# A change to a kernel

A Trainium2 kernel in raw Bass. Each change is traced through the code before it is run; then its result is given, and at the end why.

## The inputs

From the reference program:

~~~python
kernel_name = 'mk_adaln_attn_ffn_d1_seqx_r8_2bda4a'
~~~

The reference program's inputs, by name, type and shape:

~~~text
x: float32 [64, 32, 512]
cond_128: float32 [64, 128]
fside_S_0: float32 [32]
L0_cond_W0: float32 [128, 128]
L0_cond_b0: float32 [128]
L0_cond_W1: float32 [128, 128]
L0_cond_b1: float32 [128]
L0_cond_W2: float32 [128, 8]
L0_cond_b2: float32 [8]
L0_cond_weight: float32 [8, 32, 32, 1]
L0_cond_bias_k: float32 [8, 32]
L0_attn_Wq: float32 [512, 4096]
L0_attn_bq: float32 [4096]
L0_attn_Wk: float32 [512, 4096]
L0_attn_bk: float32 [4096]
L0_attn_Wv: float32 [512, 4096]
L0_attn_bv: float32 [4096]
L0_attn_Wo: float32 [4096, 512]
L0_attn_bo: float32 [512]
L0_attn_gq: float32 [4096]
L0_attn_gk: float32 [4096]
L0_cond2_weight: float32 [32, 8, 9]
L0_cond2_c_weight: float32 [32, 128]
L0_ffn_qweight_t: int8 [512, 512]
L0_ffn_wscale: float32 [512]
L0_ffn_bias: float32 [512]
~~~

## The kernel

This version passes the check below. Parts that the changes do not touch are left out, as marked.

~~~python
from contextlib import ExitStack
import numpy as np
import concourse.bass as bass
from concourse import mybir
BATCH, SEQ, DM = 64, 32, 512
ROWS = BATCH * SEQ
P = 128
QUADS = P // SEQ
GROUPS = ROWS // P
HALVES = 2
HG = GROUPS // HALVES
HROWS = HG * P
CHUNK = 512
CHUNKS = HROWS // CHUNK
HEADS, HD = 32, 128
INNER = HEADS * HD
KT = DM // P
PAIRS = HEADS // 2
PIECE = 2 * KT * HD
NEXP = 8
# ... lines 21 to 24 left out
XW = DM + 2 * PAD
EPS = 1e-6
SCALE = float(HD) ** -0.5
# ... lines 28 to 31 left out
for _name, _n in (("cT", BATCH), ("cTq", BATCH), ("w0", HD), ("w1", HD), ("b0", 1), ("b1", 1), ("w2", NEXP),
                  ("b2", NEXP), ("mix", 2 * SEQ * NEXP), ("ccw", SEQ), ("fside", 1), ("convw", TSETS * SEQ),
                  ("bq", HEADS), ("bk", HEADS), ("bv", HEADS), ("gq", HEADS), ("gk", HEADS)):
    PACK[_name] = slice(_at, _at + _n)
    _at += _n
PACK_COLS = _at
UNITS = PAIRS * HG
PROJ = 4 * HEADS
PIECES = HEADS + 2 * PAIRS
def program(nc, x, pack, rowc, wqk, wv, wo, qw, out):
# ... lines 42 to 46 left out
    x1d = nc.dram_tensor("x1_scratch", (ROWS, DM), f32).ap()
    ctx = ExitStack()
    with ctx:
        def sb(name, shape, dt, stack=ctx):
            return stack.enter_context(nc.sbuf_tensor(name, shape, dt))
        def sem(name):
            return ctx.enter_context(nc.semaphore(name))
        cst = sb("cst", [P, PACK_COLS], f32)
        rows = sb("rows", [P, 3, DM], f32)
        ones = sb("ones", [P, P], f32)
        hc = sb("hc", [P, 5, HEADS], f32)
        hcur = [sb(f"hcur{i}", [P, 5], f32) for i in range(2)]
# ... lines 59 to 64 stand in the diff
            return cst[:, PACK[name]]
        attn = ExitStack()
        hTh = sb("hTh", [P, KT, HROWS], f32r, attn)
        hTl = sb("hTl", [P, KT, HROWS], f32r, attn)
        sc = sb("sc", [P, HEADS * HG * SEQ], f32, attn)
        xin = sc[:, 0:HG * DM]
        prod = sc[:, HG * DM:HG * DM + 4 * 2 * SEQ * NEXP]
        raw = [sb(f"raw{i}", [P, PIECE], f32, attn) for i in range(2)]
        w1h = [sb(f"w1h{i}", [P, PIECE], f32r, attn) for i in range(2)]
        w1l = [sb(f"w1l{i}", [P, PIECE], f32r, attn) for i in range(2)]
# ... lines 75 to 78 left out
        acc = sb("acc", [P, 2, HROWS], f32, attn)
        mean = sb("mean", [P, HG * SEQ + HG], f32, attn)
        rr = sb("rr", [P, HG, SEQ], f32, attn)
        bd = sb("bd", [P, HG, P], f32, attn)
        bdb = sb("bdb", [P, HG, P], f32, attn)
        phase = ExitStack()
        qk = [[sb(f"{n}T{i}", [P, HROWS], f32, phase) for i in range(2)] for n in "qk"]
        sq = [sb(f"sq{i}", [P, CHUNK], f32, phase) for i in range(4)]
        phase.close()
# ... lines 88 to 100 stand in the diff
        smr = sb("smr", [P, 2 * HG], f32, phase)
        phase.close()
        attn.close()
        ffn = ExitStack()
        SL = 4
        xim = [sb(f"xim{i}", [P, QUADS, XW], f32, ffn) for i in range(SL)]
        xg = [sb(f"xg{i}", [P, DM], f32, ffn) for i in range(SL)]
        qwi = sb("qwi", [P, KT, DM], i8, ffn)
        qwb = sb("qwb", [P, KT, DM], bf16, ffn)
# ... lines 110 to 114 left out
        qT = [sb(f"qTr{i}", [P, KT, P], bf16, ffn) for i in range(2)]
        st = [sb(f"st{i}", [P, 4], f32, ffn) for i in range(SL)]
        zz = [sb(f"zz{i}", [P, DM], f32, ffn) for i in range(2)]
        zo = [sb(f"zo{i}", [P, DM], f32, ffn) for i in range(SL)]
        ffn.close()
        ps = ctx.enter_context(nc.psum_tensor("ps", [P, 8, 512], f32))
        s_cst = sem("s_cst")
        s_rows = sem("s_rows")
        s_x = sem("s_x")
        s_raw = [sem("s_raw0"), sem("s_raw1")]
        s_cut = sem("s_cut")
        s_split = sem("s_split")
# ... lines 127 to 132 stand in the diff
        s_att = sem("s_att")
        s_atx = sem("s_atx")
        s_mp = sem("s_mp")
        s_mix = sem("s_mix")
        s_bd = sem("s_bd")
        s_ht = sem("s_ht")
# ... lines 139 to 141 left out
        s_proj = sem("s_proj")
        s_pev = sem("s_pev")
        s_acc = sem("s_acc")
        s_sc = sem("s_sc")
        s_sev = sem("s_sev")
        s_tot = sem("s_tot")
        s_mean = sem("s_mean")
# ... lines 149 to 151 left out
        s_pt = sem("s_pt")
        s_v = sem("s_v")
        s_vev = sem("s_vev")
        s_pv = sem("s_pv")
        s_oh = sem("s_oh")
        s_ol = sem("s_ol")
        s_y = sem("s_y")
        s_ya = sem("s_ya")
        s_x1 = sem("s_x1")
        s_qw = sem("s_qw")
# ... lines 162 to 167 stand in the diff
        s_tr = sem("s_tr")
        s_qT = sem("s_qT")
        s_d = sem("s_d")
        s_xb = sem("s_xb")
# ... lines 172 to 199 stand in the diff
        @block.sync
        def _(sp):
            sp.dma_start(cst[:], pack).then_inc(s_cst, 16)
            xr = x.rearrange("(h g p) n -> h p g n", h=HALVES, p=P)
            x1r = x1d.rearrange("(h g p) n -> h p g n", h=HALVES, p=P)
            xo = xin.rearrange("p (g n) -> p g n", g=HG)
            for h in range(HALVES):
                if h:
                    sp.wait_ge(s_pt, h * PAIRS)
                sp.dma_start(xo, xr[h]).then_inc(s_x, 16)
                for s in range(2):
                    if h:
                        sp.wait_ge(s_split, h * PIECES + s - 1)
                    sp.dma_start(raw[s][:], wqk[s]).then_inc(s_raw[s], 16)
                if h:
                    sp.wait_ge(s_ya, h * UNITS)
                    sp.dma_start(x1r[h - 1], yacc[:]).then_inc(s_x1, 16)
                with sp.Fori(1, HEADS // 2) as i:
                    for s in range(2):
                        sp.wait_ge(s_split, 2 * i + (h * PIECES + s - 1))
                        sp.dma_start(raw[s][:], wqk[bass.ds(2 * i + s, 1)].rearrange("a p n -> p (a n)")
                                     ).then_inc(s_raw[s], 16)
                with sp.Fori(0, PAIRS) as i:
                    for s, w in ((0, wv), (1, wo)):
# ... lines 224 to 253 stand in the diff
        def _(pool):
            pool.dma_start(rows[:], rowc).then_inc(s_rows, 16)
            nc.gpsimd.memset(ones[:], 1.0).then_inc(s_init, 1)
# ... lines 257 to 272 stand in the diff
                              w1h[s], w1l[s])
                def pair(i, s, used):
                    n = h * (PIECES // 2) + HEADS // 2 + 2 * i + s + 1
# ... lines 276 to 286 stand in the diff
                nc.gpsimd.memset(xim[s][:, :, 0:PAD], 0.0)
                last = nc.gpsimd.memset(xim[s][:, :, DM:XW], 0.0)
            last.then_inc(s_fin, 1)
            pool.wait_ge(s_init, 4)
            nc.gpsimd.affine_select(out=ident[:], in_=ident[:], compare_op=ALU.not_equal, fill=1.0, base=0,
# ... lines 292 to 298 stand in the diff
            mm = nc.tensor.matmul
            pe.wait_ge(s_cst, 16)
            mm(ps[:, 4, 0:BATCH], c_("w0"), c_("cT"), start=True, stop=True).then_inc(s_mlp, 1)
            for q in range(QUADS):
                last = mm(ps[32 * q:32 * q + 32, 7, 0:GROUPS], c_("ccw"),
                          c_("cTq")[:, q * GROUPS:(q + 1) * GROUPS], start=True, stop=True,
                          tile_position=(0, 32 * q))
            last.then_inc(s_mlp, 1)
# ... lines 307 to 318 stand in the diff
                    if not first:
                        pe.wait_ge(s_pev, h * PROJ + 4 * i + m - 3)
                    c = m % 2
                    for kt in range(KT):
                        w = slice((m // 2) * KT * HD + kt * HD, (m // 2) * KT * HD + (kt + 1) * HD)
                        for j, (a, b) in enumerate(((w1h, hTh), (w1l, hTh), (w1h, hTl))):
                            last = mm(ps[:, m, :], a[s][:, w], b[:, kt, c * CHUNK:(c + 1) * CHUNK],
                                      start=kt == 0 and j == 0, stop=kt == KT - 1 and j == 2)
                    last.then_inc(s_proj, 1)
            def scores(h, i, s, first):
                pe.wait_ge(s_pev, h * PROJ + 4 * i + 4)
                if not first:
                    pe.wait_ge(s_sev, h * HEADS + i - 1)
                for g in range(HG):
                    for q in range(QUADS):
                        r = slice(g * P + 32 * q, g * P + 32 * q + 32)
# ... lines 335 to 347 stand in the diff
                       start=True, stop=False)
                    for g in range(4):
                        last = mm(ps[:, t % 4, g * P:(g + 1) * P],
                                  xin[:, (4 * c + g) * DM + kt * P:(4 * c + g) * DM + (kt + 1) * P],
# ... lines 352 to 358 stand in the diff
                proj(h, 2, 0, False)
                scores(h, 1, 1, True)
                with pe.Fori(1, HEADS // 2 - 1) as i:
                    proj(h, 2 * i + 1, 1, False)
                    scores(h, 2 * i, 0, False)
                    proj(h, 2 * i + 2, 0, False)
                    scores(h, 2 * i + 1, 1, False)
                proj(h, HEADS - 1, 1, False)
                scores(h, HEADS - 2, 0, False)
# ... lines 368 to 412 stand in the diff
                                          b[s][:, hh * DM:(hh + 1) * DM], start=hh == 0 and j == 0,
                                          stop=hh == 1 and j == 2)
                        last.then_inc(s_y, 1)
                run_units(pe, step)
# ... lines 417 to 423 stand in the diff
                        for q in range(QUADS):
                            last = mm(ps[32 * q:32 * q + 32, k % SL, :],
                                      c_("convw")[:, t * SEQ:(t + 1) * SEQ],
                                      xim[k % SL][:, q, t * TPAR:t * TPAR + DM], start=t == 0,
                                      stop=t == TSETS - 1, tile_position=(0, 32 * q))
                    last.then_inc(s_cv, 1)
                v = k - 2
                if there(i, v):
# ... lines 432 to 435 left out
                        pe.wait_ge(s_fin, 2)
                    for kt in range(KT):
                        last = nc.tensor.transpose(ps[:, 4 + v % 2, 0:256].bitcast(bf16)[:, kt * P:(kt + 1) * P],
                                                   qb[v % 2][:, kt * P:(kt + 1) * P], ident[:])
                    last.then_inc(s_tr, 1)
# ... lines 441 to 454 stand in the diff
            fn = nc.scalar.activation
            act.wait_ge(s_mlp, 1)
            fn(gel1[:], ps[:, 4, 0:BATCH], ACT.Gelu, bias=c_("b0")).then_inc(s_gel, 1)
            act.wait_ge(s_mlp, 3)
# ... lines 459 to 473 stand in the diff
                       ).then_inc(s_hth, 1)
                def evac(i, s, j, first):
                    n = 2 * i + s
                    fn(hcur[s][:], hc[:, :, bass.ds(n, 1)].rearrange("p a o -> p (a o)"), ACT.Copy).then_inc(s_hc, 1)
                    act.wait_ge(s_hc, h * HEADS + n + 1)
                    bq, bk, _, g, gb = (hcur[s][:, j:j + 1] for j in range(5))
                    for m in range(4):
                        c = slice((m % 2) * CHUNK, (m % 2 + 1) * CHUNK)
                        act.wait_ge(s_proj, h * PROJ + 4 * n + m + 1)
                        if not first:
                            act.wait_ge(s_acc, h * PROJ + 4 * n + m - 3)
                        fn(sq[m][:], ps[:, m, :], ACT.Square, bias=bq if m < 2 else bk)
                        if j and m == 0:
                            act.wait_ge(s_sc, h * HEADS + n - 1)
                        if m < 2:
                            fn(qk[0][s][:, c], ps[:, m, :], ACT.Identity, bias=gb, scale=g).then_inc(s_pev, 1)
                        else:
                            fn(qk[1][s][:, c], ps[:, m, :], ACT.Identity, bias=bk).then_inc(s_pev, 1)
# ... lines 492 to 494 left out
                with act.Fori(1, HEADS // 2) as i:
                    evac(i, 0, 1, False)
                    evac(i, 1, 1, False)
                act.wait_ge(s_mean, 3 * h + 2)
                fn(mean[:], mean[:], ACT.Sqrt).then_inc(s_sqrt, 1)
                def exps(i, n):
# ... lines 501 to 531 stand in the diff
                    act.wait_ge(s_cv, n + 1)
                    if k >= 2:
                        act.wait_ge(s_q, 6 * n - 6)
                    fn(yc[k % 2][:], ps[:, k % SL, :], ACT.Identity, bias=convb[:, bass.ds(n, 1)]
                       ).then_inc(s_yc, 1)
                v = k - 2
                if there(i, v):
                    act.wait_ge(s_tr, SL * i + v + 1)
                    if v >= 2:
# ... lines 541 to 547 stand in the diff
            red = nc.vector.tensor_reduce
            dve.wait_ge(s_cst, 16)
            nc.vector.tensor_copy(hc[:, 0:3, :].rearrange("p a n -> p (a n)"),
                                  cst[:, PACK["bq"].start:PACK["bv"].stop])
            tt(hc[:, 3, :], c_("gq"), c_("gk"), ALU.mult).then_inc(s_gs, 1)
            dve.wait_ge(s_gs, 1)
            tt(hc[:, 4, :], hc[:, 3, :], c_("bq"), ALU.mult).then_inc(s_gs, 1)
# ... lines 555 to 562 stand in the diff
            tt(att[:], ps[:, 6, 0:GROUPS * NEXP].rearrange("p (g e) -> p g e", e=NEXP),
               c_("b2").rearrange("p (o e) -> p o e", o=1).to_broadcast([P, GROUPS, NEXP]), ALU.add
               ).then_inc(s_att, 1)
            dve.wait_ge(s_att, 1)
            red(amt[:, 0:GROUPS], att[:], AX, ALU.max).then_inc(s_att, 1)
            dve.wait_ge(s_att, 2)
            tt(att[:], att[:], a3, ALU.subtract).then_inc(s_att, 1)
            dve.wait_ge(s_atx, 1)
            red(amt[:, GROUPS:], att[:], AX, ALU.add).then_inc(s_att, 1)
            dve.wait_ge(s_att, 4)
            nc.vector.reciprocal(amt[:, GROUPS:], amt[:, GROUPS:]).then_inc(s_att, 1)
# ... lines 574 to 580 stand in the diff
                tt(pr, c_("mix").rearrange("p (o m e) -> p o m e", o=1, e=NEXP).to_broadcast([P, 4, 2 * SEQ, NEXP]),
                   att[:, 4 * c:4 * c + 4, :].rearrange("p g (o e) -> p g o e", o=1
                                                        ).to_broadcast([P, 4, 2 * SEQ, NEXP]),
# ... lines 584 to 599 stand in the diff
                        dve.wait_ge(s_pev, h * PROJ + 4 * n + m + 1)
                        if first:
                            nc.vector.tensor_copy(a, sq[m][:]).then_inc(s_acc, 1)
                        else:
                            dve.wait_ge(s_acc, h * PROJ + 4 * n + m - 3)
                            tt(a, a, sq[m][:], ALU.add).then_inc(s_acc, 1)
                def score_out(n, s):
                    dve.wait_ge(s_sc, h * HEADS + n + 1)
                    ts(sc[:, bass.ds(n * HG * SEQ, HG * SEQ)], ps[:, S0 + s, 0:HG * SEQ], 1.0, None, ALU.mult
                       ).then_inc(s_sev, 1)
                squares(0, True)
                with dve.Fori(0, HEADS // 2 - 1) as i:
# ... lines 612 to 615 left out
                squares(HEADS - 1, False)
                score_out(HEADS - 2, 0)
                score_out(HEADS - 1, 1)
                dve.wait_ge(s_tot, h + 1)
                mk = mean[:, 0:HG * SEQ].rearrange("p (g j) -> p g j", j=SEQ)
                for c in range(CHUNKS):
# ... lines 622 to 630 stand in the diff
                stt(rr[:], mk, SCALE,
                    mean[:, HG * SEQ:].rearrange("p (g o) -> p g o", o=1).to_broadcast([P, HG, SEQ]),
                    ALU.mult, ALU.mult).then_inc(s_mean, 1)
                dve.wait_ge(s_mean, 3 * h + 3)
                def softmax(i, n, part):
# ... lines 636 to 642 stand in the diff
                           rr[:].rearrange("p (o g) j -> p o (g j)", o=1).to_broadcast([P, 2, HG * SEQ]), ALU.mult
                           ).then_inc(s_sm, 1)
                    elif part == 1:
                        dve.wait_ge(s_sm, b + 1)
                        red(smx[:], sma[:], AX, ALU.max).then_inc(s_sm, 1)
                    elif part == 2:
                        dve.wait_ge(s_sm, b + 2)
                        tt(sma[:], sma[:], smx[:].rearrange("p (g o) -> p g o", o=1).to_broadcast(wide),
                           ALU.subtract).then_inc(s_sm, 1)
                    elif part == 4:
                        dve.wait_ge(s_exp, h * PAIRS + 2 * i + n + 1)
                        red(smr[:], smb[:], AX, ALU.add).then_inc(s_sm, 1)
                    elif part == 5:
                        dve.wait_ge(s_sm, b + 4)
                        nc.vector.reciprocal(smr[:], smr[:]).then_inc(s_sm, 1)
                        dve.wait_ge(s_sm, b + 5)
                        tt(sma[:], smb[:], smr[:].rearrange("p (g o) -> p g o", o=1).to_broadcast(wide),
# ... lines 660 to 683 stand in the diff
                        softmax(i, k // HG + 1, k % HG)
                run_units(dve, step)
            def group(i, k):
                if there(i, k):
                    n = SL * i + k
# ... lines 689 to 693 left out
                    ts(guarded, am, 1.0 / QMAX, 1e-12, ALU.mult, ALU.max).then_inc(s_q, 1)
                    ts(isc, am, 1.0 / QMAX, None, ALU.mult)
# ... lines 696 to 698 left out
                    ts(b[:], a[:], inv, QMAX, ALU.mult, ALU.min).then_inc(s_q, 1)
                    dve.wait_ge(s_q, 6 * n + 4)
                    ts(qr[k % 2][:], b[:], -QMAX, ROUND, ALU.max, ALU.add).then_inc(s_q, 1)
# ... lines 702 to 704 left out
                    ts(qb[k % 2][:], qr[k % 2][:], -ROUND, None, ALU.add).then_inc(s_q, 1)
                w = k - 3
                if there(i, w):
                    n = SL * i + w
                    dve.wait_ge(s_d, n + 1)
                    stt(zz[w % 2][:], ps[:, 6 + w % 2, :], st[w % SL][:, 3:4], rows[:, 1, :], ALU.mult, ALU.mult
# ... lines 711 to 717 stand in the diff
def kernel(x, cond_128, fside_S_0, L0_cond_W0, L0_cond_b0, L0_cond_W1, L0_cond_b1, L0_cond_W2, L0_cond_b2,
           L0_cond_weight, L0_cond_bias_k, L0_attn_Wq, L0_attn_bq, L0_attn_Wk, L0_attn_bk, L0_attn_Wv, L0_attn_bv,
           L0_attn_Wo, L0_attn_bo, L0_attn_gq, L0_attn_gk, L0_cond2_weight, L0_cond2_c_weight, L0_ffn_qweight_t,
           L0_ffn_wscale, L0_ffn_bias):
    import concourse.bacc as bacc
# ... lines 723 to 727 left out
    a[:, PACK["cTq"]] = c.reshape(GROUPS, QUADS, CD).transpose(2, 1, 0).reshape(CD, BATCH)
# ... lines 729 to 732 left out
    a[:, PACK["w2"]] = L0_cond_W2
    a[:, PACK["b2"]] = np.asarray(L0_cond_b2)[None, :]
    mix = np.zeros((SEQ, 2 * SEQ, NEXP), f)
    mix[:, 0:SEQ] = np.asarray(L0_cond_weight)[..., 0].transpose(2, 1, 0)
    mix[0, SEQ:] = np.asarray(L0_cond_bias_k).T
    a[:, PACK["mix"]] = np.tile(mix.reshape(SEQ, -1), (QUADS, 1))
    a[:, PACK["ccw"]] = np.asarray(L0_cond2_c_weight).T
    a[:, PACK["fside"]] = np.tile(np.asarray(fside_S_0), QUADS)[:, None]
    w = np.asarray(L0_cond2_weight)
    per = w.shape[1]
    conv = np.zeros((TPAR, SEQ, TSETS, SEQ), f)
    for t in range(TAPS):
        for o in range(SEQ):
# ... lines 746 to 748 left out
    for n, v in (("bq", L0_attn_bq), ("bk", L0_attn_bk), ("bv", L0_attn_bv), ("gq", L0_attn_gq), ("gk", L0_attn_gk)):
        a[:, PACK[n]] = np.asarray(v).reshape(HEADS, HD).T
    rowc = np.ascontiguousarray(np.broadcast_to(
        np.stack([np.asarray(v) for v in (L0_attn_bo, L0_ffn_wscale, L0_ffn_bias)])[None], (P, 3, DM)))
    wqk = np.stack([np.asarray(v).reshape(KT, P, HEADS, HD).transpose(2, 1, 0, 3) for v in (L0_attn_Wq, L0_attn_Wk)],
                   axis=2).reshape(HEADS, P, PIECE)
    wv = np.asarray(L0_attn_Wv).reshape(KT, P, PAIRS, 2 * HD).transpose(2, 1, 0, 3).reshape(PAIRS, P, PIECE)
    wo = np.asarray(L0_attn_Wo).reshape(PAIRS, 2, HD, DM).transpose(0, 2, 1, 3).reshape(PAIRS, P, PIECE)
    qw = np.ascontiguousarray(np.asarray(L0_ffn_qweight_t).reshape(KT, P, DM).transpose(1, 0, 2)).view(np.int32)
    arrays = {"x": np.asarray(x).reshape(ROWS, DM), "pack": a, "rowc": rowc, "wqk": wqk, "wv": wv, "wo": wo,
              "qw": qw.reshape(P, KT * DM // 4)}
# ... lines 760 to 766 left out
    return r.results[0]["out"].reshape(BATCH, SEQ, DM)
~~~

## The check

Each version is built for the chip and then run in the instruction-level simulator with its race detector on. The run must end, and the outputs must be finite and agree with the reference within bounds. A version can fail by a data race, a semaphore race, a deadlock, NaN or inf, wrong values, a read of memory that it has not written, or a refusal by the build. The simulator fills memory that was never written with NaN and refuses most reads of bytes that still belong to an earlier tile. The race detector takes semaphore waits and drains, with what follows from them, as order. Queue order serves between TensorE's matmuls and transposes, except in the row-tile case below; on another engine it does not order a compute instruction's write after an earlier compute instruction's read, whatever the distance. It also counts as data races, when nothing orders them, two engines on one PSUM bank and 32-partition quadrant, reads included; two matmuls from different row tiles of one tiling mode into one bank and quadrant; and two Pool instructions in which different Q7 cores both read or both write the same 16 partitions, the cores being counted from each operand's start partition. A wait on an engine's compute instruction covers its earlier compute instructions. Most reads of SBUF or PSUM bytes last written under another tensor's name are refused, padding included.

## Change 1, to the kernel above

~~~diff
--- before.py
+++ after.py
@@ -59,6 +59,7 @@
         convb = sb("convb", [P, GROUPS], f32)
         att = sb("att", [P, GROUPS, NEXP], f32)
         amt = sb("amt", [P, 2 * GROUPS], f32)
+        bvp = [sb(f"bvp{i}", [P, 2], f32) for i in range(2)]
         mixT = sb("mixT", [P, GROUPS, 2 * SEQ], f32)
         yacc = sb("yacc", [P, HG, DM], f32)
         def c_(name):
@@ -88,13 +89,13 @@
         phase = ExitStack()
         gel1 = sb("gel1", [P, BATCH], f32, phase)
         gel2 = sb("gel2", [P, BATCH], f32, phase)
-        gel2r = sb("gel2r", [P, BATCH, SEQ], f32, phase)
+        gw = sb("gw", [P, BATCH, NEXP], f32, phase)
         phase.close()
         phase = ExitStack()
-        vt = [sb(f"vt{i}", [P, 2 * HD], f32, phase) for i in range(2)]
+        vt = [sb(f"vt{i}", [P, 2 * HD], f32, phase) for i in range(4)]
         oh = [sb(f"oh{i}", [P, 2, P], f32r, phase) for i in range(2)]
         ol = [sb(f"ol{i}", [P, 2, P], f32r, phase) for i in range(2)]
-        pt = [sb(f"pt{i}", [P, 2, HG, SEQ], f32, phase) for i in range(2)]
+        pt = [sb(f"pt{i}", [P, 2, HG, P], f32, phase) for i in range(2)]
         sma = sb("sma", [P, 2 * HG, SEQ], f32, phase)
         smb = sb("smb", [P, 2 * HG, SEQ], f32, phase)
         smx = sb("smx", [P, 2 * HG], f32, phase)
@@ -127,6 +128,7 @@
         s_init = sem("s_init")
         s_gs = sem("s_gs")
         s_hc = sem("s_hc")
+        s_bv = sem("s_bv")
         s_mlp = sem("s_mlp")
         s_gel = sem("s_gel")
         s_rep = sem("s_rep")
@@ -162,6 +164,8 @@
         s_fin = sem("s_fin")
         s_qwb = sem("s_qwb")
         s_xim = [sem(f"s_xim{i}") for i in range(SL)]
+        s_xg = [sem(f"s_xg{i}") for i in range(SL)]
+        s_ptz = sem("s_ptz")
         s_cv = sem("s_cv")
         s_yc = sem("s_yc")
         s_q = sem("s_q")
@@ -172,28 +176,29 @@
         s_z = sem("s_z")
         s_zo = sem("s_zo")
         s_out = [sem(f"s_out{i}") for i in range(SL)]
-        V0, Y0, S0, O0 = 0, 2, 4, 4
+        VB, Y0, S0, O0 = (0, 1, 6, 7), 2, 4, 4
         def rnd(t):
             return t.bitcast(f32)
-        LOOPS = PAIRS // 2 - 1
+        FILL, TURN = 6, 2 * HG
+        TURNS = PAIRS // 2 - 1
         def run_units(eng, step):
-            for k in range(3):
+            for k in range(FILL):
                 step(0, k)
-            with eng.Fori(0, LOOPS) as i:
-                for k in range(3, 2 * HG + 3):
+            with eng.Fori(0, TURNS) as i:
+                for k in range(FILL, FILL + TURN):
                     step(i, k)
-            for k in range(3, 2 * HG + 2):
-                step(LOOPS, k)
+            for k in range(FILL, TURN + 4):
+                step(TURNS, k)
         def live(i, k):
-            return k >= 0 and not (isinstance(i, int) and 16 * i + k >= UNITS)
+            return k >= 0 and not (isinstance(i, int) and TURN * i + k >= UNITS)
         def run_groups(eng, step):
-            for k in range(SL):
+            for k in range(2 * SL - 1):
                 step(0, k)
-            with eng.Fori(0, GROUPS // SL - 1) as i:
-                for k in range(SL, 2 * SL):
+            with eng.Fori(0, GROUPS // SL - 2) as i:
+                for k in range(2 * SL - 1, 3 * SL - 1):
                     step(i, k)
-            for k in range(SL, 2 * SL - 1):
-                step(GROUPS // SL - 1, k)
+            for k in range(2 * SL - 1, 3 * SL - 1):
+                step(GROUPS // SL - 2, k)
         def there(i, k):
             return k >= 0 and not (isinstance(i, int) and SL * i + k >= GROUPS)
         block = ctx.enter_context(nc.Block())
@@ -224,30 +229,22 @@
                         sp.wait_ge(s_split, 2 * i + (h * PIECES + HEADS + s - 1))
                         sp.dma_start(raw[s][:], w[bass.ds(i, 1)].rearrange("a p n -> p (a n)")
                                      ).then_inc(s_raw[s], 16)
-            sp.wait_ge(s_ya, HALVES * UNITS)
-            sp.dma_start(x1r[HALVES - 1], yacc[:]).then_inc(s_x1, 16)
-            rowg = x1d.rearrange("(g p) n -> g p n", p=P)
             chan = x1d.rearrange("(g q i) n -> g i q n", q=QUADS, i=SEQ)
-            outg = out.rearrange("(g p) n -> g p n", p=P)
             def load(g, s):
                 for t in range(TPAR):
                     sp.dma_start(xim[s][32 * t:32 * t + 32, :, PAD - t:PAD - t + DM],
                                  chan[bass.ds(g, 1)].rearrange("a i q n -> i (a q) n")).then_inc(s_xim[s], 16)
-                sp.dma_start(xg[s][:], rowg[bass.ds(g, 1)].rearrange("a p n -> p (a n)")).then_inc(s_xim[s], 16)
             sp.wait_ge(s_fin, 1)
-            sp.wait_ge(s_x1, 16 * HALVES)
+            sp.wait_ge(s_x1, 16)
             for s in range(SL):
                 load(s, s)
+            sp.wait_ge(s_ya, HALVES * UNITS)
+            sp.dma_start(x1r[HALVES - 1], yacc[:]).then_inc(s_x1, 16)
+            sp.wait_ge(s_x1, 16 * HALVES)
             with sp.Fori(0, GROUPS // SL - 1) as i:
                 for s in range(SL):
-                    sp.wait_ge(s_zo, SL * i + s + 1)
-                    sp.dma_start(outg[bass.ds(SL * i + s, 1)].rearrange("a p n -> p (a n)"), zo[s][:]
-                                 ).then_inc(s_out[s], 16)
+                    sp.wait_ge(s_cv, SL * i + s + 1)
                     load(SL * i + s + SL, s)
-            for s in range(SL):
-                sp.wait_ge(s_zo, GROUPS - SL + s + 1)
-                sp.dma_start(outg[GROUPS - SL + s], zo[s][:]).then_inc(s_out[s], 16)
-            sp.wait_ge(s_x1, 16 * HALVES)
             for s in range(SL):
                 sp.wait_ge(s_out[s], 16 * (GROUPS // SL))
         @block.gpsimd
@@ -257,16 +254,17 @@
             nc.gpsimd.memset(bd[:], 0.0).then_inc(s_init, 1)
             nc.gpsimd.memset(bdb[:], 0.0).then_inc(s_init, 1)
             def split(h, k, s, n, used, hi, lo):
-                pool.wait_ge(*used)
+                if used:
+                    pool.wait_ge(*used)
                 pool.wait_ge(s_raw[s], 16 * n)
                 nc.gpsimd.tensor_tensor(hi[:], raw[s][:], ones[:, 0:1].to_broadcast([P, PIECE]), ALU.mult
                                         ).then_inc(s_cut, 1)
                 pool.wait_ge(s_cut, h * PIECES + k + 1)
                 nc.gpsimd.tensor_tensor(lo[:], raw[s][:], rnd(hi[:]), ALU.subtract).then_inc(s_split, 1)
             pool.wait_ge(s_init, 3)
-            with pool.Fori(0, HALVES) as h:
+            for h in range(HALVES):
                 for s in range(2):
-                    split(h, s, s, h * (PIECES // 2) + 1, (s_proj, h * PROJ), w1h[s], w1l[s])
+                    split(h, s, s, h * (PIECES // 2) + 1, h and (s_proj, h * PROJ), w1h[s], w1l[s])
                 with pool.Fori(1, HEADS // 2) as i:
                     for s in range(2):
                         split(h, 2 * i + s, s, h * (PIECES // 2) + i + 1, (s_proj, h * PROJ + 8 * i + 4 * (s - 1)),
@@ -276,11 +274,15 @@
                     split(h, HEADS + 4 * i + 2 * s, 0, n, used, wvh[s], wvl[s])
                     split(h, HEADS + 4 * i + 2 * s + 1, 1, n, used, woh[s], wol[s])
                 for s in range(2):
-                    pair(0, s, (s_y, h * UNITS))
+                    pair(0, s, h and (s_y, h * UNITS))
+                pool.wait_ge(s_sc, h * HEADS + HEADS)
+                pool.wait_ge(s_acc, h * PROJ + PROJ)
+                for s in range(2):
+                    nc.gpsimd.memset(pt[s][:], 0.0).then_inc(s_ptz, 1)
                 with pool.Fori(1, PAIRS // 2) as i:
                     for s in range(2):
                         pair(i, s, (s_y, h * UNITS + 2 * HG * i + HG * (s - 1)))
-            pool.wait_ge(s_ya, HALVES * UNITS)
+            pool.wait_ge(s_v, HALVES * UNITS)
             pool.wait_ge(s_pt, HALVES * PAIRS)
             nc.gpsimd.memset(ident[:], 0.0).then_inc(s_init, 1)
             for s in range(SL):
@@ -292,7 +294,7 @@
                                     pattern=[[-1, P]], channel_multiplier=1).then_inc(s_fin, 1)
             with pool.Fori(0, GROUPS // SL) as i:
                 for s in range(SL):
-                    pool.wait_ge(s_xim[s], 80 * i + 80)
+                    pool.wait_ge(s_xg[s], 16 * i + 16)
                     nc.gpsimd.tensor_tensor(xg[s][:], xg[s][:], rows[:, 2, :], ALU.add).then_inc(s_xb, 1)
         @block.tensor
         def _(pe):
@@ -307,12 +309,12 @@
             pe.wait_ge(s_gel, 1)
             mm(ps[:, 5, 0:BATCH], c_("w1"), gel1[:], start=True, stop=True).then_inc(s_mlp, 1)
             pe.wait_ge(s_rep, 1)
-            for g in range(GROUPS):
-                last = mm(ps[:, 6, g * NEXP:(g + 1) * NEXP],
-                          gel2r[:, QUADS * g:QUADS * g + QUADS, :].rearrange("p b j -> p (b j)"), c_("w2"),
-                          start=True, stop=True)
+            pe.wait_ge(s_init, 3)
+            for q in range(QUADS):
+                last = mm(ps[32 * q:32 * q + 32, 6, 0:GROUPS * NEXP], ones[:, 0:32],
+                          gw[:].rearrange("p (g q) e -> p q g e", q=QUADS)[:, q], start=True, stop=True,
+                          tile_position=(0, 32 * q))
             last.then_inc(s_mlp, 1)
-            pe.wait_ge(s_init, 3)
             def proj(h, i, s, first):
                 pe.wait_ge(s_split, h * PIECES + i + 1)
                 for m in range(4):
@@ -335,13 +337,15 @@
                         last = mm(ps[32 * q:32 * q + 32, S0 + s, g * SEQ:(g + 1) * SEQ], qk[0][s][:, r],
                                   qk[1][s][:, r], start=True, stop=True, tile_position=(0, 32 * q))
                 last.then_inc(s_sc, 1)
-            with pe.Fori(0, HALVES) as h:
+            for h in range(HALVES):
                 pe.wait_ge(s_x, 16 * h + 16)
-                pe.wait_ge(s_bd, h + 1)
-                pe.wait_ge(s_ya, h * UNITS)
-                pe.wait_ge(s_vev, h * UNITS)
+                if h:
+                    pe.wait_ge(s_ya, h * UNITS)
+                    pe.wait_ge(s_vev, h * UNITS)
                 for t in range(2 * KT):
                     c, kt = t // KT, t % KT
+                    if kt == 0:
+                        pe.wait_ge(s_bd, CHUNKS * h + c + 1)
                     if t >= 4:
                         pe.wait_ge(s_htl, h * 2 * KT + t - 3)
                     mm(ps[:, t % 4, :], ones[:], bdb[:, 4 * c:4 * c + 4, :].rearrange("p g r -> p (g r)"),
@@ -352,7 +356,8 @@
                                   bd[:, 4 * c + g, :], start=False, stop=g == 3)
                     last.then_inc(s_ht, 1)
                 pe.wait_ge(s_htl, h * 2 * KT + 2 * KT)
-                pe.wait_ge(s_ol, h * UNITS)
+                if h:
+                    pe.wait_ge(s_ol, h * UNITS)
                 proj(h, 0, 0, True)
                 proj(h, 1, 1, False)
                 scores(h, 0, 0, True)
@@ -368,45 +373,44 @@
                 scores(h, HEADS - 1, 1, False)
                 pe.wait_ge(s_acc, h * PROJ + PROJ)
                 for c in range(CHUNKS):
-                    mm(ps[:, 6 + c, :], ones[:], acc[:, 1, c * CHUNK:(c + 1) * CHUNK], start=True, stop=True)
+                    pe.wait_ge(s_sev, h * HEADS + HEADS - 1 + c)
+                    mm(ps[:, S0 + c, :], ones[:], acc[:, 1, c * CHUNK:(c + 1) * CHUNK], start=True, stop=True)
                 for g in range(HG):
-                    last = mm(ps[:, 2, g:g + 1], acc[:, 0, g * P:(g + 1) * P], ones[:, 0:1], start=True, stop=True)
+                    last = mm(ps[:, 3, g:g + 1], acc[:, 0, g * P:(g + 1) * P], ones[:, 0:1], start=True, stop=True)
                 last.then_inc(s_tot, 1)
                 def step(i, k):
                     if live(i, k):
                         s, g = (k // HG) % 2, k % HG
                         if g == 0:
                             pe.wait_ge(s_split, h * PIECES + HEADS + 4 * i + 2 * (k // HG) + 1)
-                        if k >= 2:
-                            pe.wait_ge(s_vev, h * UNITS + 16 * i + k - 1)
+                        if k >= 4:
+                            pe.wait_ge(s_vev, h * UNITS + TURN * i + k - 3)
                         for kt in range(KT):
                             w = slice(kt * 2 * HD, (kt + 1) * 2 * HD)
                             for j, (a, b) in enumerate(((hTh, wvh), (hTl, wvh), (hTh, wvl))):
-                                last = mm(ps[:, V0 + k % 2, 0:2 * HD], a[:, kt, g * P:(g + 1) * P], b[s][:, w],
+                                last = mm(ps[:, VB[k % 4], 0:2 * HD], a[:, kt, g * P:(g + 1) * P], b[s][:, w],
                                           start=kt == 0 and j == 0, stop=kt == KT - 1 and j == 2)
                         last.then_inc(s_v, 1)
-                    if k >= 1 and live(i, k - 1):
-                        u = k - 1
+                    u = k - 3
+                    if live(i, u):
                         s, g = (u // HG) % 2, u % HG
-                        pe.wait_ge(s_vev, h * UNITS + 16 * i + u + 1)
-                        pe.wait_ge(s_ol, h * UNITS + 16 * i + u)
+                        pe.wait_ge(s_vev, h * UNITS + TURN * i + u + 1)
+                        if u >= 2:
+                            pe.wait_ge(s_ol, h * UNITS + TURN * i + u - 1)
                         if g == 0:
                             pe.wait_ge(s_pt, h * PAIRS + 2 * i + u // HG + 1)
                         for hh in range(2):
-                            for q in range(QUADS):
-                                r = slice(32 * q, 32 * q + 32)
-                                last = mm(ps[:, O0 + q, hh * SEQ:(hh + 1) * SEQ],
-                                          vt[u % 2][r, hh * HD:(hh + 1) * HD], pt[s][r, hh, g, :],
-                                          start=True, stop=True, tile_position=(32 * q, 0))
+                            last = mm(ps[:, O0 + u % 2, hh * P:(hh + 1) * P], vt[u % 4][:, hh * HD:(hh + 1) * HD],
+                                      pt[s][:, hh, g, :], start=True, stop=True)
                         last.then_inc(s_pv, 1)
-                    if k >= 2 and live(i, k - 2):
-                        u = k - 2
+                    u = k - 4
+                    if live(i, u):
                         s, g = (u // HG) % 2, u % HG
                         if g == 0:
                             pe.wait_ge(s_split, h * PIECES + HEADS + 4 * i + 2 * (u // HG) + 2)
-                        pe.wait_ge(s_ol, h * UNITS + 16 * i + u + 1)
-                        if u:
-                            pe.wait_ge(s_ya, h * UNITS + 16 * i + u - 1)
+                        pe.wait_ge(s_ol, h * UNITS + TURN * i + u + 1)
+                        if u >= 2:
+                            pe.wait_ge(s_ya, h * UNITS + TURN * i + u - 1)
                         for hh in range(2):
                             for j, (a, b) in enumerate(((oh, woh), (ol, woh), (oh, wol))):
                                 last = mm(ps[:, Y0 + u % 2, :], a[u % 2][:, hh, :],
@@ -417,7 +421,7 @@
             def group(i, k):
                 if there(i, k):
                     n = SL * i + k
-                    pe.wait_ge(s_xim[k % SL], 80 * i + 80 * (k // SL) + 80)
+                    pe.wait_ge(s_xim[k % SL], 64 * i + 64 * (k // SL) + 64)
                     if k >= SL:
                         pe.wait_ge(s_yc, n - 3)
                     for t in range(TSETS):
@@ -441,14 +445,16 @@
                 w = k - 3
                 if there(i, w):
                     pe.wait_ge(s_qT, SL * i + w + 1)
-                    if w:
+                    if w >= 2:
                         pe.wait_ge(s_z, SL * i + w - 1)
-                    else:
+                    elif w == 0:
                         pe.wait_ge(s_qwb, 1)
                     for kt in range(KT):
                         last = mm(ps[:, 6 + w % 2, :], qT[w % 2][:, kt, :], qwb[:, kt, :], start=kt == 0,
                                   stop=kt == KT - 1)
                     last.then_inc(s_d, 1)
+            pe.wait_ge(s_ya, HALVES * UNITS)
+            pe.wait_ge(s_vev, HALVES * UNITS)
             run_groups(pe, group)
         @block.scalar
         def _(act):
@@ -459,15 +465,20 @@
             fn(gel2[:], ps[:, 5, 0:BATCH], ACT.Gelu, bias=c_("b1")).then_inc(s_gel, 1)
             act.wait_ge(s_att, 3)
             fn(att[:], att[:], ACT.Exp).then_inc(s_atx, 1)
-            with act.Fori(0, HALVES) as h:
+            def blocks(h):
                 act.wait_ge(s_init, 3)
-                act.wait_ge(s_mix, 2 * h + 2)
-                act.wait_ge(s_ht, h * 2 * KT)
-                for j, t in enumerate((bd, bdb)):
-                    for q in range(QUADS):
-                        r = slice(32 * q, 32 * q + 32)
-                        last = fn(t[r, :, r], mixT[r, bass.ds(h * HG, HG), j * SEQ:(j + 1) * SEQ], ACT.Copy)
-                last.then_inc(s_bd, 1)
+                if h:
+                    act.wait_ge(s_ht, h * 2 * KT)
+                for c in range(CHUNKS):
+                    act.wait_ge(s_mix, CHUNKS * h + c + 1)
+                    for j, t in enumerate((bd, bdb)):
+                        for q in range(QUADS):
+                            r = slice(32 * q, 32 * q + 32)
+                            last = fn(t[r, 4 * c:4 * c + 4, r],
+                                      mixT[r, h * HG + 4 * c:h * HG + 4 * c + 4, j * SEQ:(j + 1) * SEQ], ACT.Copy)
+                    last.then_inc(s_bd, 1)
+            blocks(0)
+            for h in range(HALVES):
                 for t in range(2 * KT):
                     act.wait_ge(s_ht, h * 2 * KT + t + 1)
                     fn(hTh[:, t % KT, (t // KT) * CHUNK:(t // KT + 1) * CHUNK], ps[:, t % 4, :], ACT.Copy
@@ -501,31 +512,45 @@
                     act.wait_ge(s_sm, h * 6 * PAIRS + 12 * i + 6 * n + 3)
                     fn(smb[:], sma[:], ACT.Exp).then_inc(s_exp, 1)
                 exps(0, 0)
+                if h + 1 < HALVES:
+                    blocks(h + 1)
                 def step(i, k):
                     if live(i, k):
-                        act.wait_ge(s_v, h * UNITS + 16 * i + k + 1)
-                        if k >= 2:
-                            act.wait_ge(s_pv, h * UNITS + 16 * i + k - 1)
-                        fn(vt[k % 2][:], ps[:, V0 + k % 2, 0:2 * HD], ACT.Copy).then_inc(s_vev, 1)
+                        act.wait_ge(s_v, h * UNITS + TURN * i + k + 1)
+                        if k >= 4:
+                            act.wait_ge(s_pv, h * UNITS + TURN * i + k - 3)
+                        fn(vt[k % 4][:], ps[:, VB[k % 4], 0:2 * HD], ACT.Copy).then_inc(s_vev, 1)
                     if live(i, k) and k % HG == 3 and live(i, k + HG):
                         exps(i, k // HG + 1)
-                    if k >= 1 and live(i, k - 1):
-                        u = k - 1
-                        act.wait_ge(s_cst, 16)
-                        act.wait_ge(s_pv, h * UNITS + 16 * i + u + 1)
+                    u = k - 3
+                    if live(i, u):
+                        s = (u // HG) % 2
+                        if u % HG == 0:
+                            fn(bvp[s][:], hc[:, 2, bass.ds(4 * i + 2 * (u // HG), 2)], ACT.Copy).then_inc(s_bv, 1)
+                            act.wait_ge(s_bv, h * PAIRS + 2 * i + u // HG + 1)
+                        act.wait_ge(s_pv, h * UNITS + TURN * i + u + 1)
                         if u >= 2:
-                            act.wait_ge(s_y, h * UNITS + 16 * i + u - 1)
+                            act.wait_ge(s_y, h * UNITS + TURN * i + u - 1)
                         for hh in range(2):
-                            last = fn(oh[u % 2][:, hh, :].rearrange("p (q r) -> p q r", q=QUADS),
-                                      ps[:, O0:O0 + QUADS, hh * SEQ:(hh + 1) * SEQ], ACT.Identity,
-                                      bias=c_("bv")[:, bass.ds(4 * i + 2 * (u // HG) + hh, 1)])
+                            last = fn(oh[u % 2][:, hh, :], ps[:, O0 + u % 2, hh * P:(hh + 1) * P], ACT.Identity,
+                                      bias=bvp[s][:, hh:hh + 1])
                         last.then_inc(s_oh, 1)
                 run_units(act, step)
             act.wait_ge(s_ya, HALVES * UNITS)
             act.dma_start(qwi[:].rearrange("p k n -> p (k n)").bitcast(i32), qw).then_inc(s_qw, 16)
             act.wait_ge(s_qw, 16)
             fn(qwb[:], qwi[:], ACT.Copy).then_inc(s_qwb, 1)
+            rowg = x1d.rearrange("(g p) n -> g p n", p=P)
+            outg = out.rearrange("(g p) n -> g p n", p=P)
             def group(i, k):
+                u = k - SL
+                if there(i, u):
+                    act.wait_ge(s_zo, SL * i + u + 1)
+                    act.dma_start(outg[bass.ds(SL * i + u, 1)].rearrange("a p n -> p (a n)"), zo[u % SL][:]
+                                  ).then_inc(s_out[u % SL], 16)
+                if there(i, k):
+                    act.dma_start(xg[k % SL][:], rowg[bass.ds(SL * i + k, 1)].rearrange("a p n -> p (a n)")
+                                  ).then_inc(s_xg[k % SL], 16)
                 if there(i, k):
                     n = SL * i + k
                     act.wait_ge(s_cst, 16)
@@ -541,7 +566,10 @@
                         act.wait_ge(s_d, SL * i + v - 1)
                     fn(qT[v % 2][:].rearrange("p k r -> p (k r)"), ps[:, 4 + v % 2, 0:256].bitcast(bf16),
                        ACT.Copy).then_inc(s_qT, 1)
+            act.wait_ge(s_x1, 16 * HALVES)
             run_groups(act, group)
+            act.wait_ge(s_zo, GROUPS)
+            act.dma_start(outg[GROUPS - 1], zo[(GROUPS - 1) % SL][:]).then_inc(s_out[(GROUPS - 1) % SL], 16)
         @block.vector
         def _(dve):
             tt, ts, stt = nc.vector.tensor_tensor, nc.vector.tensor_scalar, nc.vector.scalar_tensor_tensor
@@ -555,8 +583,9 @@
             dve.wait_ge(s_mlp, 2)
             ts(convb[:], ps[:, 7, 0:GROUPS], c_("fside"), None, ALU.add)
             dve.wait_ge(s_gel, 2)
-            nc.vector.tensor_copy(gel2r[:], gel2[:].rearrange("p (b o) -> p b o", o=1).to_broadcast([P, BATCH, SEQ])
-                                  ).then_inc(s_rep, 1)
+            tt(gw[:], gel2[:].rearrange("p (b o) -> p b o", o=1).to_broadcast([P, BATCH, NEXP]),
+               c_("w2").rearrange("p (o e) -> p o e", o=1).to_broadcast([P, BATCH, NEXP]), ALU.mult
+               ).then_inc(s_rep, 1)
             a3 = amt[:, 0:GROUPS].rearrange("p (g o) -> p g o", o=1).to_broadcast([P, GROUPS, NEXP])
             r3 = amt[:, GROUPS:].rearrange("p (g o) -> p g o", o=1).to_broadcast([P, GROUPS, NEXP])
             dve.wait_ge(s_mlp, 4)
@@ -574,7 +603,7 @@
             dve.wait_ge(s_att, 5)
             tt(att[:], att[:], r3, ALU.mult).then_inc(s_att, 1)
             dve.wait_ge(s_att, 6)
-            for c in range(GROUPS // 4):
+            def mixing(c):
                 pr = prod.rearrange("p (g m e) -> p g m e", g=4, e=NEXP)
                 if c:
                     dve.wait_ge(s_mix, c)
@@ -584,16 +613,22 @@
                    ALU.mult).then_inc(s_mp, 1)
                 dve.wait_ge(s_mp, c + 1)
                 red(mixT[:, 4 * c:4 * c + 4, :], pr, AX, ALU.add).then_inc(s_mix, 1)
+            for c in range(CHUNKS):
+                mixing(c)
             dve.wait_ge(s_rows, 16)
-            with dve.Fori(0, HALVES) as h:
+            for h in range(HALVES):
                 for t in range(2 * KT):
                     dve.wait_ge(s_hth, h * 2 * KT + t + 1)
                     d = (slice(None), t % KT, slice((t // KT) * CHUNK, (t // KT + 1) * CHUNK))
                     tt(hTl[d], ps[:, t % 4, :], rnd(hTh[d]), ALU.subtract).then_inc(s_htl, 1)
-                dve.wait_ge(s_x1, 16 * h)
+                if h:
+                    dve.wait_ge(s_x1, 16 * h)
                 dve.wait_ge(s_x, 16 * h + 16)
                 tt(yacc[:], xin.rearrange("p (g n) -> p g n", g=HG),
                    rows[:, 0:1, :].to_broadcast([P, HG, DM]), ALU.add).then_inc(s_yi, 1)
+                if h == 0:
+                    for c in range(CHUNKS, HALVES * CHUNKS):
+                        mixing(c)
                 def squares(n, first):
                     for m in range(4):
                         a = acc[:, m // 2, (m % 2) * CHUNK:(m % 2 + 1) * CHUNK]
@@ -622,9 +657,9 @@
                     for q in range(QUADS):
                         r = slice(32 * q, 32 * q + 32)
                         ts(mk[r, 4 * c:4 * c + 4, :],
-                           ps[r, 6 + c, :].rearrange("p (g r) -> p g r", g=4)[:, :, r],
+                           ps[r, S0 + c, :].rearrange("p (g r) -> p g r", g=4)[:, :, r],
                            1.0 / INNER, EPS, ALU.mult, ALU.add)
-                ts(mean[:, HG * SEQ:], ps[:, 2, 0:HG], 1.0 / INNER, EPS, ALU.mult, ALU.add).then_inc(s_mean, 1)
+                ts(mean[:, HG * SEQ:], ps[:, 3, 0:HG], 1.0 / INNER, EPS, ALU.mult, ALU.add).then_inc(s_mean, 1)
                 dve.wait_ge(s_mean, 3 * h + 1)
                 nc.vector.reciprocal(mean[:], mean[:]).then_inc(s_mean, 1)
                 dve.wait_ge(s_sqrt, h + 1)
@@ -636,7 +671,8 @@
                     b = h * 6 * PAIRS + 12 * i + 6 * n
                     wide = [P, 2 * HG, SEQ]
                     if part == 0:
-                        dve.wait_ge(s_pt, h * PAIRS + 2 * i + n)
+                        if h or n:
+                            dve.wait_ge(s_pt, h * PAIRS + 2 * i + n)
                         tt(sma[:].rearrange("p (a g) j -> p a (g j)", a=2),
                            sc[:, bass.ds((2 * i + n) * 2 * HG * SEQ, 2 * HG * SEQ)
                               ].rearrange("p (a m) -> p a m", a=2),
@@ -660,24 +696,27 @@
                            ALU.mult).then_inc(s_sm, 1)
                     elif part == 6:
                         dve.wait_ge(s_sm, b + 6)
-                        nc.vector.transpose(pt[n % 2][:].rearrange("p a g i -> p (a g i)"),
-                                            sma[:].rearrange("p g j -> p (g j)")).then_inc(s_pt, 1)
+                        if n < 2:
+                            dve.wait_ge(s_ptz, 2 * h + 2)
+                        for q in range(QUADS):
+                            r = slice(32 * q, 32 * q + 32)
+                            last = nc.vector.transpose(pt[n % 2][r, :, :, r].rearrange("p a g i -> p (a g) i"),
+                                                       sma[r, :, :])
+                        last.then_inc(s_pt, 1)
                 for part in range(7):
                     softmax(0, 0, part)
                 def step(i, k):
-                    if k >= 1 and live(i, k - 1):
-                        u = k - 1
-                        dve.wait_ge(s_oh, h * UNITS + 16 * i + u + 1)
+                    u = k - 3
+                    if live(i, u):
+                        dve.wait_ge(s_oh, h * UNITS + TURN * i + u + 1)
                         for hh in range(2):
-                            last = stt(ol[u % 2][:, hh, :].rearrange("p (q r) -> p q r", q=QUADS),
-                                       ps[:, O0:O0 + QUADS, hh * SEQ:(hh + 1) * SEQ],
+                            last = stt(ol[u % 2][:, hh, :], ps[:, O0 + u % 2, hh * P:(hh + 1) * P],
                                        c_("bv")[:, bass.ds(4 * i + 2 * (u // HG) + hh, 1)],
-                                       rnd(oh[u % 2][:, hh, :]).rearrange("p (q r) -> p q r", q=QUADS),
-                                       ALU.add, ALU.subtract)
+                                       rnd(oh[u % 2][:, hh, :]), ALU.add, ALU.subtract)
                         last.then_inc(s_ol, 1)
-                    if k >= 2 and live(i, k - 2):
-                        u = k - 2
-                        dve.wait_ge(s_y, h * UNITS + 16 * i + u + 1)
+                    u = k - 4
+                    if live(i, u):
+                        dve.wait_ge(s_y, h * UNITS + TURN * i + u + 1)
                         tt(yacc[:, u % HG, :], yacc[:, u % HG, :], ps[:, Y0 + u % 2, :], ALU.add
                            ).then_inc(s_ya, 1)
                     if live(i, k) and live(i, k + HG - k % HG):
@@ -711,7 +750,7 @@
                         ).then_inc(s_z, 1)
                     dve.wait_ge(s_z, n + 1)
                     dve.wait_ge(s_xb, n + 1)
-                    if w >= SL or not isinstance(i, int):
+                    if w >= SL:
                         dve.wait_ge(s_out[w % SL], 16 * i + 16 * (w // SL))
                     tt(zo[w % SL][:], zz[w % 2][:], xg[w % SL][:], ALU.add).then_inc(s_zo, 1)
             run_groups(dve, group)
~~~

### Trace

1. Hunks in diff order.
 - New `bvp`; `gel2r` becomes `gw`; `vt` grows to 4; `pt` widens to `[P, 2, HG, P]`.
 - New semaphores `s_bv`, `s_xg`, `s_ptz`.
 - `V0` becomes `VB = (0, 1, 6, 7)`; Y0=2, S0=6, O0=4. `run_units` fills 6 steps, `run_groups` fills 7.
 - Sync: early `load` of four groups, reload on `s_cv`, `xg` loads and output stores moved to the scalar queue.
 - Pool: unrolled halves, `pt` memsets, `s_v` wait in place of `s_ya`, `s_xg` wait.
 - PE: `gw` matmuls, `s_bd` per chunk, totals in banks 6, 7 and 3, V step four deep, PV with full K, lags 3 and 4.
 - Scalar: `blocks(h)`, `bvp`, DMAs inside `group`.
 - Vector: `gw`, split `mixing`, mean reading banks 6, 7 and 3, transposes into diagonal blocks, lags 3 and 4.

2. `gw`: DVE writes `gel2 * w2` and increments `s_rep`; PE waits `s_rep` 1 and `s_init` 3. Output is 32 partitions by 16*8 = 128 columns in bank 6, one column tile per q. The view `(g q) -> q g` gives batch 4g+q on partitions 32q, which matches the row layout of `att`. The Trainium skill's page on PSUM keeps different quadrants of one bank free of collision, and DVE waits `s_mlp` 4. Closed.

3. `pt` memset: `pt` shares bytes with `qk` and `sq`. Could it overwrite live data? Pool waits `s_sc` h*32+32 (PE has read `qk`) and `s_acc` (DVE has read `sq`). In half 1, the `s_sc` wait also follows every PV read of half 0 in PE order. The first transposes wait `s_ptz` 2h+2 for n = 0 and 1; later pairs write only diagonal blocks, so the zeros stay. Could Pool's wait deadlock? All w1 splits precede it, and `pair(0, s)` needs only raw loads and, in half 1, `s_y` 128. Closed.

4. Four-deep V with `vt`. At k=4, bank VB[0] is reused; PE waits `s_vev` base+1, which is unit 0 evacuated. The scalar engine waits `s_pv` base+1 before rewriting `vt[0]`. Unit u=0 runs PV at k=3 after `s_vev` base+1. Loop: TURN=16, so k=6..21; k%4 is stable since 16%4 = 0. TURNS=7, the tail i=7 has k=6..19, units up to 127 through `live`; u=k-4 reaches 112+15 = 127. Counts close.

5. O banks 4 and 5: unit u=2 waits `s_ol` base+1, so `oh`/`ol` of unit 0 have been drained from bank 4. `s_ol` follows `s_oh`, so the scalar read is covered too. Y banks 2 and 3: u=2 waits `s_ya` base+1. Closed.

6. Banks 6 and 7 now have two users at the end of the score phase. PE writes `ps[:, S0 + c, :]` for c=0,1, so banks 6 and 7, after `s_sev` h*32+31+c; that protects the score reads. It then writes bank 3 and increments `s_tot`. DVE waits `s_tot` h+1 and reads `ps[r, S0 + c, :]` in eight `ts` instructions and `ps[:, 3, 0:HG]`, the last incrementing `s_mean`. Does PE hold back before reusing those banks?

7. PE's next instructions are `step(0, 0)` onward. k=0: wait `s_split` h*PIECES+33, then VB[0] = bank 0. k=1: no wait, bank 1. k=2: g=2, so no `s_split` wait; k<4, so no `s_vev` wait; u=-1 is not live. Twelve matmuls go to `ps[:, VB[2], 0:256]` = bank 6, the first with `start=True`. k=3: likewise, V goes to bank 7 before the u=0 PV waits are reached.

8. Does something indirect order k=2 after the mean reads? The `s_split` count at k=0 comes from Pool splitting `wv[0]`: it waits only on raw data, `s_cut` and, in half 1, `s_y` 128 of the former half. None of these follows `s_mean` of this half. The scalar engine does wait `s_mean` before the square root, but PE first waits on a V evacuation at the u=0 PV of k=3, after both bank 6 and bank 7 have been written. The other waits on PE before this, `s_acc` and `s_sev`, concern DVE work before the mean. No printed line closes it. In the old code V used banks 0 and 1 while the mean was read from 6, 7 and 2, and bank 2 was reached only through Y behind evacuations.

9. So PE writes bank 6, all four quadrants, while DVE may be reading totals there in both halves. The Trainium skill's PSUM page says the hardware neither arbitrates nor stalls two engines on one bank and quadrant, and the check counts it as a race. PE needs only two V units (24 matmuls) between `s_tot` and bank 6, while DVE does four reads of bank 6 and four of bank 7. Overwritten totals would also give wrong values, but the unordered pair itself is already a fault.

10. FFN start: `xim` covers the first 32 KiB (`hTh`, `hTl`) and some of `sc`. Pool's memsets wait `s_v` 256 and `s_pt` 32, so V reads and softmax reads of `sc` are past. Loads wait `s_fin` 1 and `s_x1` 16; groups 0..3 lie in the half already stored. Later loads follow `s_x1` 32. Closed.

11. FFN loop: `run_groups` fills k=0..6, two trips of k=7..10, tail i=2. Scalar at k stores u=k-4 after `s_zo`, then reloads `xg[k%4]`, whose reader was that same addition. DVE at w=4..7 waits `s_out` 16i+16, one earlier store per slot. Stores: groups 0..14 in the loop, 15 at the end, 64 per slot in total. `s_xim` gains 64 a load, matching PE's 64i+64(k//4)+64. No cycle of waits appears.

12. `mixing(2..3)` on DVE reuses `prod` inside `sc`; `s_mix` c orders its writes, and later `s_acc` waits on DVE cover its reads before `score_out` reaches those columns. `blocks(1)` waits `s_ht` 8 and `s_mix` 3 and 4. `bvp[s]` is rewritten two pairs later, after its readers were followed through `s_y`. Closed.

13. Weighing: the V writes to banks 6 and 7 at k=2 and 3 against the mean reads stand unordered on every schedule, with no wait between. The race is met before any comparison of values, in half 0. The forecast is a data race on PSUM banks 6 and 7.

Verdict before the run: it fails with a data race (chance of passing: 5 in 100).

### Result

The version passed the check.

## Why change 1 passed

A near version failed with a data race:

~~~text
PsumBankConflict: PSUM bank conflict (core 0): PE WRITE(ps) and the earlier DVE READ(ps) both use PSUM bank 2, partitions 0-31, and nothing orders them: the earlier instruction is DVE instruction #1466 and engine PE is only synchronized with DVE instructions through #1465.
Prior Instruction I-6084 : DVE TensorTensor wait:S[s_y]>=255 out=[dt.float32@yacc_set+3072:[[4096, 128], [1, 512]]] in=[dt.float32@yacc_set+3072:[[4096, 128], [1, 512]], dt.float32@ps_set+1024:[[4096, 128], [1, 512]]] op=AluOpType.add  update:S[s_ya]++1
[cut]
~~~

From that version to this one:

~~~diff
--- before.py
+++ after.py
@@ -454,4 +454,6 @@
                                   stop=kt == KT - 1)
                     last.then_inc(s_d, 1)
+            pe.wait_ge(s_ya, HALVES * UNITS)
+            pe.wait_ge(s_vev, HALVES * UNITS)
             run_groups(pe, group)
         @block.scalar
~~~

The change lets the convolution start early: the first four `load(s, s)` calls now wait `sp.wait_ge(s_x1, 16)`, where the old ones waited `s_x1` 32, which implied `s_ya` 256. Pool's `s_fin` likewise no longer follows `s_ya`. So `s_xim` says nothing about the last Y reads.

The lines that close this are `pe.wait_ge(s_ya, HALVES * UNITS)` and `pe.wait_ge(s_vev, HALVES * UNITS)` before `run_groups`. Without them, PE's last unit waits only `s_ya` base+126, while group 2 writes bank `k % SL` = 2. The message names the DVE add waiting `s_y` 255: half 1, local unit 126, bank Y0 + 126 % 2 = 2, `yacc` slot 6 (offset 3072). PE is synchronized one instruction short of it. The `s_ya` wait does the work; the last PV already waits `s_vev` 256.

The deciding rule, from the message and the check, matches the Trainium skill's PSUM page: two engines on one bank and quadrant need an order.

At the score end, `VB, Y0, S0, O0 = (0, 1, 6, 7), 2, 4, 4` puts the totals in banks 4 and 5, apart from V's 6 and 7. PV, which reuses 4 and 5, first waits `s_pt`, which DVE raises after its mean reads.

On a chip. No chip run of this version is shown, and a pass in the simulator leaves that open.

The trace in hindsight. Step 1 went wrong: "Y0=2, S0=6, O0=4". The printed tuple `VB, Y0, S0, O0 = (0, 1, 6, 7), 2, 4, 4` has four targets, and the second value after the nested tuple gives S0 = 4. Steps 6 to 9 and 13 build the race on that number: `ps[:, S0 + c, :]` is banks 4 and 5, so V in 6 and 7 at k=2 and 3 meets no mean read. Unpacking the tuple would have shown it, as would the old `0, 2, 4, 4`, which keeps S0 unchanged.

Step 5 treats banks 4 and 5 as only the O banks and misses that the mean is read there; `s_pt` closes it.

No step visits the handover from `run_units` to `run_groups` on PE. Step 10 notes the loads after `s_x1` 16 but checks only SBUF and DRAM, not that the removed wait had also ordered the PSUM banks.

To carry over. When a change renames or nests PSUM bank constants, unpack the tuple by hand before naming a bank conflict. When it weakens a load's wait to start the next phase early, check which PSUM reads that wait had also ordered before the next matmuls.
